# A change to a kernel

A Trainium2 kernel in raw Bass for eight cores. Each change is traced through the code before it is run; then its result is given, and at the end why.

## The inputs

From the reference program:

~~~python
kernel_name = 'mk_recurrent_d1_jaxref_1024_415e88'
~~~

The reference program's inputs, by name, type and shape, before any split over the cores:

~~~text
L0_attn_x: float32 [8, 4096, 1024]
L0_attn_W_qkv: float32 [1024, 3072]
L0_attn_b_qkv: float32 [3072]
L0_attn_ln_w: float32 [1024]
L0_attn_ln_b: float32 [1024]
L0_ffn_wqkv: float32 [2, 1024, 1536]
L0_ffn_q_scale: float32 [2, 64]
L0_ffn_k_scale: float32 [2, 64]
L0_ffn_wo: float32 [2, 512, 1024]
L0_ffn_ln_g: float32 [2, 1024]
L0_ffn_ln_b: float32 [2, 1024]
L0_ffn_w1: float32 [2, 1024, 5460]
L0_ffn_b1: float32 [2, 5460]
L0_ffn_w2: float32 [2, 2730, 1024]
L0_ffn_b2: float32 [2, 1024]
~~~

## The kernel

This version passes the check below. Parts that the changes do not touch are left out, as marked.

~~~python
import numpy as np
import ml_dtypes
import concourse.bass as bass
import concourse.mybir as mybir
from concourse.bass_utils import run_bass_kernel_spmd
from contextlib import ExitStack
F32 = mybir.dt.float32
BF16 = mybir.dt.bfloat16
AF = mybir.ActivationFunctionType
ALU = mybir.AluOpType
AX = mybir.AxisListType
NT = 4096
D = 1024
NKC = 8
WIN = 512
NW = NT // WIN
HEADS = 8
DH = 64
HID = 2730
PAIRS = 22
NTC = 8
NSTEP = 2 * NW
BF = ml_dtypes.bfloat16
def _host_consts():
# ... lines 25 to 27 left out
    half = np.arange(0, DH, 2, dtype=np.float64)
# ... lines 29 to 32 left out
    base = (half + 0.4 * DH) / (1.4 * DH)
    power = (t - NT // 2) / float(WIN // 2)
    scale = base[None, :] ** power[:, None]
    scale = np.concatenate([scale, scale], axis=-1)
# ... lines 37 to 41 left out
    jj = np.arange(128)[:, None]
# ... lines 43 to 45 left out
    past = np.where(jj >= r, 1.0, 0.0)
    fut = np.where(jj <= r, 1.0, 0.0)
    c["mask_pf"] = np.concatenate([past, fut], axis=1).astype(BF)
    c["eps_col"] = np.full((128, 1), 1.0e-5, np.float32)
    return c
# ... lines 51 to 57 stand in the diff
                                                         (128, D)))
    p["bqv_bc"] = rep(bq[2048:3072])
    p["lnw_bc"] = rep(inputs["L0_attn_ln_w"])
    p["lnb_bc"] = rep(inputs["L0_attn_ln_b"])
    wqkv = np.asarray(inputs["L0_ffn_wqkv"], np.float32)
    p["wqkv"] = np.ascontiguousarray(
# ... lines 64 to 125 left out
def fill_edges(n):
    per = [80 // (4 * nch(n))] * (4 * nch(n)) if 0 <= n < NSTEP else []
# ... lines 128 to 130 left out
        e.append(e[-1] + x)
    return e
# ... lines 133 to 143 stand in the diff
    dr = {}
# ... lines 145 to 151 stand in the diff
        ("qk_sc", [128, 2 * 4 * DH], F32), ("cols", [128, NCOLS], F32),
        ("ident_bf", [128, 128], BF16), ("ones_mean", [128, 128], BF16),
        ("tabs", [NW, 128, 4 * 4 * DH], F32),
        ("mask_band", [128, 384], F32), ("mask_pf", [128, 256], BF16),
        ("eps_col", [128, 1], F32),
    ]:
# ... lines 158 to 165 stand in the diff
        return nc.alloc_sbuf_tensor_at(name, shape, dtype, offset=base + off)
    def sem(name):
        return es.enter_context(nc.semaphore(name))
    yl = at("yl", [128, 4, NT], BF16, 0)
    yh = at("yh", [128, 4, NW, WIN + 1], BF16, 32768)
    o = 65600
    ident = at("ident", [128, 128], BF16, o)
    ones_m = at("ones_m", [128, 128], BF16, o + 256)
    mask_pf = at("c_mask_pf", [128, 256], BF16, o + 512)
    eps = at("c_eps", [128, 1], F32, o + 1024)
# ... lines 176 to 180 left out
    p2 = o + 3968
    R2 = p2
    W = [at(f"W{i}", [128, 8, 512], BF16, R2 + 8192 * i) for i in range(2)]
# ... lines 184 to 212 left out
    junk = at("p1junk", [128, D], BF16, o)
    xn_sb = [at(f"p1xn{i}", [128, D], BF16, o + 2048 + 2048 * i) for i in range(4)]
    x_sb = [at(f"p1x{i}", [128, D], F32, o + 10240 + 4096 * i) for i in range(8)]
    st = {nm: at(f"p1{nm}", [128, 32], F32, o + 43008 + 128 * i)
          for i, nm in enumerate(("s1", "s2", "nm", "m2", "var", "nb"))}
    ps2 = ExitStack()
# ... lines 219 to 260 stand in the diff
    d_c1 = [sem(f"d_c1{i}") for i in range(6)]
    d_c2 = [sem(f"d_c2{i}") for i in range(2)]
    d_wo = sem("d_wo")
    d_x = [sem(f"d_x{i}") for i in range(8)]
    p1_sq, p1_s1, p1_var, p1_ex, p1_nb, p1_xn, p1_tr, p1_ev = [
        sem(n) for n in ("p1_sq", "p1_s1", "p1_var", "p1_ex", "p1_nb", "p1_xn", "p1_tr", "p1_ev")]
    d_W = [sem(f"d_W{i}") for i in range(2)]
    d_tab = sem("d_tab")
    d_w1 = [sem(f"d_w1{i}") for i in range(4)]
    d_w2 = [sem(f"d_w2{i}") for i in range(2)]
    (pe_a, pe_t, pe_w1, pe_s, pe_pv, pe_wo, pe_st, pe_w2) = [sem(n) for n in (
        "pe_a", "pe_t", "pe_w1", "pe_s", "pe_pv", "pe_wo", "pe_st", "pe_w2")]
    (a_sq, a_cp, a_v, a_rs, a_ge, a_ex, a_dn, a_ysq, a_ln, a_h2) = [sem(n) for n in (
        "a_sq", "a_cp", "a_v", "a_rs", "a_ge", "a_ex", "a_dn", "a_ysq", "a_ln", "a_h2")]
    (v_ss, v_mx, v_ra, v_qn, v_tr, v_ff, v_mk, v_o, v_y, v_yc, v_ln, v_e, v_f, v_c0) = [
# ... lines 276 to 291 stand in the diff
    def flat(t):
        a = t[:]
        if len(a.shape) == 2:
            return a
        if len(a.shape) == 3:
# ... lines 297 to 306 left out
    def ntok(kc, t0, n):
        return ycur(kc, t0 // WIN, t0 % WIN, n)
# ... lines 309 to 317 left out
    def sp_W(sp, n, r):
# ... lines 319 to 327 left out
        sp.dma_start(out=flat(W[r % 2]), in_=dr["wqks"][n // NW, r]).then_inc(d_W[r % 2], 16)
    def sp_tab(sp, n):
        if n:
            sp.wait_ge(p_t2, n * 16)
        sp.dma_start(out=flat(tab), in_=dr["tabs"][n % NW]).then_inc(d_tab, 16)
    def sp_w1(sp, s, k):
# ... lines 334 to 338 left out
        sp.dma_start(out=flat(w1sl[K % 4]), in_=dr["w1s"][s // NW, k]).then_inc(d_w1[K % 4], 16)
    def sp_w2(sp, s, c):
        C = s * 8 + c
# ... lines 342 to 345 left out
        sp.dma_start(out=flat(w2sl[C % 2]), in_=dr["w2s"][s // NW, c]).then_inc(d_w2[C % 2], 16)
    def sp_prog(sp):
        for it in range(32):
            if it >= 8:
                sp.wait_ge(p1_xn, it - 7)
            sp.dma_start(out=x_sb[it % 8][:], in_=dr["x"][it * 128:(it + 1) * 128, :]
                         ).then_inc(d_x[it % 8], 16)
        sp_W(sp, 0, 0)
# ... lines 354 to 363 stand in the diff
                if s >= 0:
                    for k in range(4, 10):
                        sp_w1(sp, s, k)
# ... lines 367 to 372 stand in the diff
                for c in range(2):
                    sp_w2(sp, s, c)
            if n < NSTEP:
# ... lines 376 to 380 left out
            if n + 1 < NSTEP:
                sp_tab(sp, n + 1)
                sp_W(sp, n + 1, 0)
                sp_W(sp, n + 1, 1)
            if s >= 0:
# ... lines 386 to 425 stand in the diff
        pl.dma_start(out=flat(wo_sb), in_=dr["wo"][l]).then_inc(d_wo, 16)
    def pool_cast(pl, i):
        if i < 3:
            pl.dma_start(out=dr["wqks"][1, i], in_=dr["wqkv"][1, i]).then_inc(d_l1, 16)
        elif i < 9:
            a, b = (i - 3) * 4, min(PAIRS, (i - 2) * 4)
            pl.dma_start(out=dr["w1s"][1, a:b].rearrange("k p f -> (k p) f"),
                         in_=dr["w1"][1, a:b].rearrange("k p f -> (k p) f")).then_inc(d_l1, 16)
        elif i < 11:
            a = (i - 9) * 4
            pl.dma_start(out=dr["w2s"][1, a:a + 4].rearrange("k p f -> (k p) f"),
# ... lines 437 to 445 stand in the diff
        for r in range(3):
            pl.dma_start(out=dr["wqks"][0, r], in_=dr["wqkv"][0, r]).then_inc(d_cq, 16)
        pool_wo(pl, 0)
        for g in range(6):
            a, b = g * 4, min(PAIRS, g * 4 + 4)
            pl.dma_start(out=dr["w1s"][0, a:b].rearrange("k p f -> (k p) f"),
# ... lines 452 to 459 left out
        pl.memset(yh[:, :, 0, 0:1], 0.0).then_inc(ini, 1)
        pl.wait_ge(d_const, NCONST)
        for s in range(-1, NSTEP):
            n = s + 1
            if n >= NSTEP:
                break
# ... lines 466 to 474 stand in the diff
                pl.tensor_tensor(out=tab[:, i], in0=tab[:, i],
                                 in1=qk_sc[:, l, i, :].unsqueeze(1).to_broadcast([128, 4, DH]),
                                 op=ALU.mult).then_inc(p_tab, 1)
            pl.wait_ge(p_tab, 4 * n + 4)
            for i in range(8):
                I = n * 8 + i
                q4 = qc[i % 2][:].rearrange("p (h t c) -> p h t c", t=2, c=32)
# ... lines 482 to 487 left out
                pl.tensor_tensor(out=t1[:].rearrange("p (h d) -> p h d", d=DH),
                                 in0=qc[i % 2][:].rearrange("p (h d) -> p h d", d=DH),
                                 in1=ta.unsqueeze(1).to_broadcast([128, 8, DH]),
                                 op=ALU.mult).then_inc(p_t1, 1)
                for t in range(2):
                    pl.tensor_tensor(out=t4[:, :, t, :], in0=q4[:, :, 1 - t, :],
                                     in1=tb[:, 32 * t:32 * t + 32].unsqueeze(1)
                                     .to_broadcast([128, 8, 32]),
                                     op=ALU.mult).then_inc(p_t2, 1)
            for j, kc in enumerate(LN_POOL):
# ... lines 498 to 501 left out
                if j >= 2:
                    pl.wait_ge(a_h2, n * 8 + LN_ORDER.index(LN_POOL[j - 2]) + 1)
                pl.tensor_tensor(out=e[:], in0=hv(kc, n % NW, 0, 512), in1=rs[:],
                                 op=ALU.mult).then_inc(p_e, 1)
# ... lines 506 to 529 stand in the diff
        if k < 2:
            if s:
                pe.wait_ge(v_yc, s * 8 - 1 if k == 0 else s * 8)
        else:
            pe.wait_ge(v_ff, K - 1)
        for ga in range(2):
            if k == 0 and ga == 1 and s:
                pe.wait_ge(v_yc, s * 8)
            for j, kc in enumerate(LN_ORDER):
                if k == 0 and ga == 0:
                    pe.wait_ge(a_h2, s * 8 + j + 1)
                mm = pe.matmul(out=PS[:, 2 * (k % 2) + ga, :],
                               lhsT=w1sl[K % 4][:, kc, ga * 128:(ga + 1) * 128],
                               rhs=h2n[:, kc, :], start=(j == 0), stop=(j == 7))
            mm.then_inc(pe_w1, 1)
    def pe_unit(pe, n, u):
        r, tt = divmod(u, 4)
# ... lines 547 to 549 left out
        if u == 0:
            pe.wait_ge(a_h2, n * 8)
# ... lines 552 to 557 left out
        for kc in range(NKC):
            mm = pe.matmul(out=PS[:, 4 + u % 3, :], lhsT=hv(kc, w, tt * 128, 128),
                           rhs=W[r % 2][:, kc, :], start=(kc == 0), stop=(kc == NKC - 1))
        mm.then_inc(pe_a, 1)
    def pe_tr(pe, n, i):
        I = n * 8 + i
# ... lines 564 to 566 left out
        for p in range(4):
            mm = pe.matmul(out=PS[:, 7, p * 128:(p + 1) * 128],
# ... lines 569 to 604 left out
    def pe_fill(pe, s, a, b):
        for m in range(a, b):
            c, fk = divmod(m, PAIRS)
            C = s * 8 + c
# ... lines 609 to 633 left out
        for kc in range(NKC):
# ... lines 635 to 640 left out
    def pe_prog(pe):
        pe.wait_ge(d_const, NCONST)
        for it in range(32):
# ... lines 644 to 646 left out
            for kc in range(NKC):
                mm = pe.matmul(out=PS[:, 2 * (it % 4) + kc // 4, (kc % 4) * 128:(kc % 4) * 128 + 128],
                               lhsT=xn_sb[it % 4][:, kc * 128:(kc + 1) * 128], rhs=ident[:],
                               start=True, stop=True)
            mm.then_inc(p1_tr, 1)
# ... lines 652 to 654 left out
        for s in range(-1, NSTEP):
# ... lines 656 to 686 left out
                pe_fill(pe, s, e[J + 2], e[J + 3])
            pe_stats(pe, n)
# ... lines 689 to 755 stand in the diff
            I = n * 8 + u
            act.wait_ge(pe_a, n * 12 + u + 1)
# ... lines 758 to 761 left out
            act.activation(out=sqb[u % 2][:], in_=S, func=AF.Square).then_inc(a_sq, 1)
# ... lines 763 to 765 left out
        else:
            tt = u - 8
# ... lines 768 to 770 left out
            dst = vt[(n % 2) * 4 + tt][:].rearrange("p g (b d) -> p g b d", d=DH)
# ... lines 772 to 774 left out
    def act_rs(act, n, b):
        B = 2 * n + b
        act.wait_ge(v_mx, B + 1)
        act.activation(out=ss[:, b], in_=ss[:, b], func=AF.Ln).then_inc(a_rs, 1)
        act.wait_ge(a_rs, 2 * B + 1)
        act.activation(out=ss[:, b], in_=ss[:, b], func=AF.Exp, scale=-0.5).then_inc(a_rs, 1)
    def act_pair(act, s, k):
# ... lines 782 to 785 left out
        act.activation(out=gel[k % 2][:], in_=PS[:, 2 * (k % 2), :], func=AF.Gelu,
                       bias=b1_c(s // NW, 0, k)).then_inc(a_ge, 1)
    def act_chunk(act, n, j):
# ... lines 789 to 797 left out
        act.activation(out=pT[(p % 2) * 5 + ci][:, :, a:e], in_=PS[:, b:b + 2, a:e], func=AF.Exp,
                       bias=negm[:, n // NW:n // NW + 1], scale=8.0).then_inc(a_ex, 1)
# ... lines 800 to 812 left out
        for kc in range(NKC):
# ... lines 814 to 824 left out
        for j, kc in enumerate(LN_ORDER):
# ... lines 826 to 837 left out
    def act_prog(act):
        act.wait_ge(d_const, NCONST)
        act.wait_ge(ini, 12)
        act.mul(out=negm[:], in_=negm[:], mul=-8.0).then_inc(ini, 1)
        for g in range(9):
            if g < 8:
                for it in range(4 * g, 4 * g + 4):
# ... lines 845 to 847 left out
                    act.activation(out=junk[:], in_=x_sb[it % 8][:], func=AF.Square,
                                   accum_out=st["s2"][:, it:it + 1]).then_inc(p1_sq, 1)
            if g >= 1:
                act.wait_ge(p1_nb, g)
                for it in range(4 * g - 4, 4 * g):
                    if it >= 4:
                        act.wait_ge(p1_tr, it - 3)
                    act.activation(out=xn_sb[it % 4][:], in_=x_sb[it % 8][:], func=AF.Identity,
                                   scale=st["var"][:, it:it + 1], bias=st["nb"][:, it:it + 1]
                                   ).then_inc(p1_xn, 1)
            if g < 8:
                gs = slice(4 * g, 4 * g + 4)
                act.wait_ge(p1_var, 3 * g + 3)
                act.activation(out=st["var"][:, gs], in_=st["var"][:, gs], func=AF.Ln,
                               bias=eps[:]).then_inc(p1_ex, 1)
                act.wait_ge(p1_ex, 2 * g + 1)
                act.activation(out=st["var"][:, gs], in_=st["var"][:, gs], func=AF.Exp,
                               scale=-0.5).then_inc(p1_ex, 1)
        act.wait_ge(ini, 13)
        for s in range(-1, NSTEP):
# ... lines 868 to 879 left out
            for j in range(4 * N):
                p, ci = divmod(j, N)
                act_chunk(act, n, j)
                if p and ci == N - 1:
                    act_den(act, n, p - 1)
# ... lines 885 to 938 stand in the diff
            dve.wait_ge(pe_w1, 2 * K + 2)
            dve.wait_ge(a_ge, K + 1)
            if k == 0 and s:
                dve.wait_ge(pe_w2, s * 8)
            dve.scalar_tensor_tensor(out=ffn[:, k, :], in0=PS[:, 2 * (k % 2) + 1, :],
                                     scalar=b1_c(s // NW, 1, k), in1=gel[k % 2][:],
                                     op0=ALU.add, op1=ALU.mult).then_inc(v_ff, 1)
# ... lines 946 to 992 left out
        (m0, m1), (c0, c1) = chunks_of(n)[ci][2:4]
# ... lines 994 to 1006 left out
    def dve_yc(dve, s, c):
        l, w = divmod(s, NW)
        C = s * 8 + c
# ... lines 1010 to 1016 left out
        kc = LN_DVE[i]
# ... lines 1018 to 1025 left out
    def dve_prog(dve):
# ... lines 1027 to 1037 left out
        for g in range(9):
# ... lines 1039 to 1045 left out
                dve.tensor_scalar(out=st["nm"][:, gs], in0=st["s1"][:, gs], scalar1=-1.0 / D,
                                  scalar2=0.0, op0=ALU.mult, op1=ALU.add).then_inc(p1_var, 1)
                dve.wait_ge(p1_var, 3 * g + 1)
                dve.tensor_mul(out=st["m2"][:, gs], in0=st["nm"][:, gs], in1=st["nm"][:, gs]
                               ).then_inc(p1_var, 1)
                dve.wait_ge(p1_var, 3 * g + 2)
                dve.wait_ge(p1_sq, 4 * g + 4)
                dve.scalar_tensor_tensor(out=st["var"][:, gs], in0=st["s2"][:, gs],
                                         scalar=1.0 / D, in1=st["m2"][:, gs], op0=ALU.mult,
                                         op1=ALU.subtract).then_inc(p1_var, 1)
            if g >= 1:
                for it in range(4 * g - 4, 4 * g):
                    dve.wait_ge(p1_tr, it + 1)
                    w, t0 = it // 4, (it % 4) * 128
                    for hl in range(2):
                        src = PS[:, 2 * (it % 4) + hl, :].rearrange("p (g t) -> p g t", t=128)
                        dst = (yl[:, :, it * 128:it * 128 + 128] if hl == 0
                               else yh[:, :, w, 1 + t0:1 + t0 + 128])
                        ev = dve.tensor_copy(out=dst, in_=src)
# ... lines 1065 to 1074 left out
        c0 = 1
        for s in range(-1, NSTEP):
# ... lines 1077 to 1088 left out
            for j in range(4 * N):
# ... lines 1090 to 1093 left out
                if s >= 0:
                    for c in groups_done(n, j):
                        dve.wait_ge(v_c0, c0)
# ... lines 1097 to 1101 left out
                    dve_yc(dve, s, c)
            dve_o(dve, n, 3)
            if s >= 0:
# ... lines 1105 to 1111 stand in the diff
                dve.tensor_tensor(out=y, in0=y, in1=PS[:, 2 + c % 2, :], op=ALU.add
                                  ).then_inc(v_y, 1)
            if s >= 0:
# ... lines 1115 to 1130 left out
            if s >= 0 and s % NW < NW - 1:
                dve.wait_ge(p_e, n * 3 + 3)
                dve.wait_ge(pe_st, n * 8 + 8)
                dve.wait_ge(v_yc, s * 8 + 8)
                dve_col0(dve, s % NW)
# ... lines 1136 to 1196 stand in the diff
    block.vector(dve_prog)
    block.gpsimd(pool_prog)
# ... lines 1199 to 1206 left out
def kernel(**inputs):
# ... lines 1208 to 1210 left out
    base = {}
# ... lines 1212 to 1223 left out
~~~

## The check

Each version is built for the chip and then run in the instruction-level simulator with its race detector on. The run must end, and the outputs must be finite and agree with the reference within bounds. A version can fail by a data race, a semaphore race, a deadlock, NaN or inf, wrong values, a read of memory that it has not written, or a refusal by the build. The simulator fills memory that was never written with NaN and refuses most reads of bytes that still belong to an earlier tile.

## Change 1, to the kernel above

~~~diff
--- before.py
+++ after.py
@@ -51,7 +51,9 @@
 def _pack_params(inputs):
     p = {}
     p["x_full"] = np.ascontiguousarray(inputs["L0_attn_x"], dtype=np.float32)
-    p["W_qkv"] = np.ascontiguousarray(inputs["L0_attn_W_qkv"], dtype=np.float32)
+    Wq = np.asarray(inputs["L0_attn_W_qkv"], np.float32)
+    p["W_qkv"] = np.ascontiguousarray(
+        Wq.reshape(8, 128, 3, D).transpose(2, 1, 0, 3).reshape(3, 128, 8 * D))
     bq = np.asarray(inputs["L0_attn_b_qkv"], dtype=np.float32)
     p["bqkv_cols"] = np.ascontiguousarray(bq[0:2048].reshape(16, 128).T)
     rep = lambda a: np.ascontiguousarray(np.broadcast_to(np.asarray(a, np.float32).reshape(1, D),
@@ -133,11 +135,20 @@
 def groups_done(n, pos):
     e = fill_edges(n)
     return [c for c in range(8) if e[pos] < 22 * (c + 1) <= e[pos + 1]]
-def nbands(tc):
-    return max(0, tc * 4 - 2)
-def bands(tc):
-    jjs = [j for j in range(tc * 4 - 2, tc * 4 + 2) if 0 <= j < 32]
-    return jjs + ([30, 31] if tc == NTC - 1 else [])
+PV_AT = {}
+S_AT = {}
+for _tc in range(NTC):
+    _tiles = [j for j in range(_tc * 4 - 2, _tc * 4 + 2) if j >= 0] + ([30, 31] if _tc == 7 else [])
+    for _i, _j in enumerate(_tiles):
+        S_AT[_tc * 24 + 17 + _i] = _j
+        PV_AT[(_tc + 1) * 24 + 1 + 4 * _i] = _j
+NG = 9 * 24 + 12
+def last_s(it):
+    g = [G for G, j in PV_AT.items() if j == it][0] + 1
+    return max([j + 1 for G, j in S_AT.items() if G < g])
+def t_before(jj):
+    g = [G for G, j in S_AT.items() if j == jj][0]
+    return max([j + 1 for G, j in PV_AT.items() if G + 1 <= g] + [0])
 def build_program():
     nc = bass.Bass("TRN2", target_bir_lowering=False)
     es = ExitStack()
@@ -145,7 +156,7 @@
     dr["x"] = nc.dram_tensor("x", [NT, D], F32, kind="ExternalInput").ap()
     dr["out"] = nc.dram_tensor("out", [NT, D], F32, kind="ExternalOutput").ap()
     for nm, shp, dt in [
-        ("W_qkv", [D, 3 * D], F32), ("bqkv_cols", [128, 16], F32),
+        ("W_qkv", [3, 128, 8 * D], F32), ("bqkv_cols", [128, 16], F32),
         ("bqv_bc", [128, D], F32), ("lnw_bc", [128, D], F32), ("lnb_bc", [128, D], F32),
         ("wqkv", [2, 3, 128, 4096], F32), ("wo", [2, 128, 4096], F32),
         ("w1", [2, PAIRS, 128, 2048], F32), ("w2", [2, 8, 128, PAIRS * 128], F32),
@@ -158,8 +169,8 @@
         dr[nm] = nc.dram_tensor(nm, shp, dt, kind="ExternalInput").ap()
     dr["w1s"] = nc.dram_tensor("w1s", [2, PAIRS, 128, 2048], BF16, kind="Internal").ap()
     dr["w2s"] = nc.dram_tensor("w2s", [2, 8, 128, PAIRS * 128], BF16, kind="Internal").ap()
-    dr["wqs"] = nc.dram_tensor("wqs", [D, 3 * D], BF16, kind="Internal").ap()
-    dr["xnTd"] = nc.dram_tensor("xnTd", [NKC, 128, NT], BF16, kind="Internal").ap()
+    dr["wqs"] = nc.dram_tensor("wqs", [3, 128, 8 * D], BF16, kind="Internal").ap()
+    dr["xnTd"] = nc.dram_tensor("xnTd", [NTC, 128, NKC, 512], BF16, kind="Internal").ap()
     dr["wqks"] = nc.dram_tensor("wqks", [2, 3, 128, 4096], BF16, kind="Internal").ap()
     base = -(-nc.sbuf_base // 32) * 32
     def at(name, shape, dtype, off):
@@ -219,42 +230,29 @@
     PS = ps2.enter_context(nc.psum_tensor("ps", [128, 8, 512], F32))
     ps2.close()
     ps3s = ExitStack()
-    ps3 = [ps3s.enter_context(nc.psum_tensor(f"ps3_{i}", [128, 512], F32)) for i in range(7)]
-    ps_tb3 = ps3s.enter_context(nc.psum_tensor("ps_tb3", [128, 1024], BF16))
+    for i in range(7):
+        ps3s.enter_context(nc.psum_tensor(f"ps_low{i}", [128, 512], F32))
+    T16 = ps3s.enter_context(nc.psum_tensor("ps_t16", [128, 1024], BF16))
     ps3s.close()
-    p3o = [p2]
-    def sb3(name, shape, dtype):
-        t = at(name, shape, dtype, p3o[0])
-        n = 4 if dtype == F32 else 2
-        for d in shape[1:]:
-            n *= d
-        p3o[0] += -(-n // 32) * 32
-        return t
-    lnw_bc = sb3("lnw_b", [128, 1024], F32)
-    lnb_bc = sb3("lnb_b", [128, 1024], F32)
-    bv_bc = sb3("bv_b", [128, 1024], F32)
-    mask_band = sb3("c_mask_band", [128, 384], F32)
-    bqkv_cols = sb3("c_bqkv_cols", [128, 16], F32)
-    x2_sb = [sb3(f"p3x2_{i}", [128, D], F32) for i in range(4)]
-    junk3 = sb3("p3junk", [128, D], BF16)
-    xnT2 = [[sb3(f"p3xnT{par}_{kc}", [128, 512], BF16) for kc in range(NKC)]
-            for par in range(2)]
-    qT3 = [sb3(f"p3qT{kc}", [128, 768], BF16) for kc in range(NKC)]
-    kT3 = [sb3(f"p3kT{kc}", [128, 768], BF16) for kc in range(NKC)]
-    v3 = [sb3(f"p3v{s}", [128, 1024], BF16) for s in range(8)]
-    wslab = [sb3(f"p3ws{i}", [128, 512], BF16) for i in range(8)]
-    vslab = [sb3(f"p3vs{i}", [128, 1024], BF16) for i in range(3)]
-    sT3 = [sb3(f"p3sT{i}", [128, 384], BF16) for i in range(4)]
-    s_nat = [sb3(f"p3sn{i}", [128, 1024], BF16) for i in range(2)]
-    t_half = sb3("p3th", [128, 512], BF16)
-    tmp3 = sb3("p3tmp", [128, 512], BF16)
-    g_sb = sb3("p3g", [128, 1024], BF16)
-    sg_sb = sb3("p3sg", [128, 1024], BF16)
-    out_sb = [sb3(f"p3out{i}", [128, D], F32) for i in range(2)]
-    osq = [sb3(f"osq{i}", [128, 1], F32) for i in range(2)]
-    orow = {nm: sb3(f"p3o{nm}", [128, 1], F32)
-            for nm in ("s1", "s1b", "mean", "m2", "var")}
-    assert base + p3o[0] <= nc.sbuf_usable_end
+    W3 = at("W3", [128, 3, NKC, D], BF16, R2)
+    xnT = [at(f"xnT{i}", [128, NKC, 512], BF16, R2 + 49152 + 8192 * i) for i in range(2)]
+    qT3 = at("qT3", [128, NKC, 768], BF16, R2 + 65536)
+    assert R2 + 77824 == o
+    kT3 = at("kT3", [128, NKC, 768], BF16, o)
+    v3 = [at(f"v3_{i}", [128, D], BF16, o + 12288 + 2048 * i) for i in range(8)]
+    sT3 = [at(f"sT3_{i}", [128, 384], BF16, o + 28672 + 768 * i if i < 5 else 65600 + 256)
+           for i in range(6)]
+    lnw_bc = at("lnw_b", [128, D], F32, o + 32512)
+    lnb_bc = at("lnb_b", [128, D], F32, o + 36608)
+    bv_bc = at("bv_b", [128, D], F32, o + 40704)
+    x2 = [at(f"x2_{i}", [128, D], F32, o + 44800 + 4096 * i) for i in range(3)]
+    sn = [at(f"sn{i}", [128, D], BF16, o + 57088 + 2048 * i) for i in range(2)]
+    g_sb = [at(f"g_sb{i}", [128, D], BF16, o + 61184 + 2048 * i) for i in range(2)]
+    ost = {nm: [at(f"o{nm}{i}", [128, 1], F32, 65600 + 1120 + 64 * i2 + 32 * i) for i in range(2)]
+           for i2, nm in enumerate(("s1", "s2", "mean", "m2", "var"))}
+    assert base + o + 65280 <= nc.sbuf_usable_end
+    mask_band = at("c_mask_band", [128, 384], F32, 65600 + 1664)
+    bqkv_cols = at("c_bqkv_cols", [128, 16], F32, 65600 + 3712)
     d_const, ini, d_spill, d_l1, d_wqs = [
         sem(n) for n in ("d_const", "ini", "d_spill", "d_l1", "d_wqs")]
     d_cq = sem("d_cq")
@@ -276,16 +274,15 @@
         sem(n) for n in ("v_ss", "v_mx", "v_ra", "v_qn", "v_tr", "v_ff", "v_mk", "v_o", "v_y",
                          "v_yc", "v_ln", "v_e", "v_f", "v_c0")]
     (p_tab, p_t1, p_t2, p_e, p_f) = [sem(n) for n in ("p_tab", "p_t1", "p_t2", "p_e", "p_f")]
-    d_row3 = sem("d_row3")
+    d_row3, d_mb = sem("d_row3"), sem("d_mb")
+    d_W3 = [sem(f"d_W3{i}") for i in range(3)]
     d_xn3 = [sem(f"d_xn3{i}") for i in range(2)]
-    d_x2 = [sem(f"d_x2{i}") for i in range(4)]
-    d_ws = [sem(f"d_ws{i}") for i in range(8)]
-    d_v3 = [sem(f"d_v3{i}") for i in range(3)]
-    d_out = [sem(f"d_out{i}") for i in range(2)]
-    (pe_q3, a_q3, pe_v3, v_v3, pe_bs, v_sT, pe_o3, a_os, ln_o, v_th, p_m3, p_a3,
-     pe_tb, a_si, v_sg, v_out) = [sem(n) for n in (
-         "pe_q3", "a_q3", "pe_v3", "v_v3", "pe_bs", "v_sT", "pe_o3", "a_os", "ln_o",
-         "v_th", "p_m3", "p_a3", "pe_tb", "a_si", "v_sg", "v_out")]
+    d_x2 = [sem(f"d_x2{i}") for i in range(3)]
+    d_out = [sem(f"d_out{i}") for i in range(3)]
+    (pe_q3, a_q3, v_v3, pe_bs, v_sT, pe_o3, v_s1, a_s2, v_st, a_st, v_sn, p_m3, p_a3,
+     pe_tb, a_si, v_out) = [sem(n) for n in (
+         "pe_q3", "a_q3", "v_v3", "pe_bs", "v_sT", "pe_o3", "v_s1", "a_s2", "v_st", "a_st",
+         "v_sn", "p_m3", "p_a3", "pe_tb", "a_si", "v_out")]
     CONSTS = [(ident, "ident_bf"), (ones_m, "ones_mean"), (mask_pf, "mask_pf"),
               (eps, "eps_col"), (cols, "cols"), (qk_sc, "qk_sc")]
     NCONST = 16 * len(CONSTS)
@@ -354,10 +351,11 @@
         sp_W(sp, 0, 1)
         sp_tab(sp, 0)
         sp.wait_ge(p1_ev, 32)
-        for kc in range(4):
-            sp.dma_start(out=dr["xnTd"][kc], in_=yl[:, kc, :]).then_inc(d_spill, 16)
-            sp.dma_start(out=dr["xnTd"][4 + kc].rearrange("p (w t) -> p w t", w=NW),
-                         in_=yh[:, kc, :, 1:WIN + 1]).then_inc(d_spill, 16)
+        for w in range(NW):
+            sp.dma_start(out=dr["xnTd"][w, :, 0:4, :], in_=yl[:, :, w * WIN:(w + 1) * WIN]
+                         ).then_inc(d_spill, 16)
+            sp.dma_start(out=dr["xnTd"][w, :, 4:8, :], in_=yh[:, :, w, 1:WIN + 1]
+                         ).then_inc(d_spill, 16)
         for s in range(-1, NSTEP):
             n = s + 1
             if n < NSTEP:
@@ -367,6 +365,19 @@
                 sp_W(sp, n, 2)
                 if n == NW:
                     sp.wait_ge(d_l1, 16 * 11)
+            else:
+                sp.wait_ge(a_h2, NSTEP * 8)
+                sp.wait_ge(d_spill, 256)
+                sp.wait_ge(d_wqs, 48)
+                sp.dma_start(out=W3[:, 0].rearrange("p k f -> p (k f)"), in_=dr["wqs"][0]
+                             ).then_inc(d_W3[0], 16)
+                for i in range(2):
+                    sp.dma_start(out=xnT[i][:], in_=dr["xnTd"][i]).then_inc(d_xn3[i], 16)
+                sp.dma_start(out=mask_band[:], in_=dr["mask_band"]).then_inc(d_mb, 16)
+                sp.dma_start(out=bqkv_cols[:], in_=dr["bqkv_cols"]).then_inc(d_mb, 16)
+                for r in range(1, 3):
+                    sp.dma_start(out=W3[:, r].rearrange("p k f -> p (k f)"), in_=dr["wqs"][r]
+                                 ).then_inc(d_W3[r], 16)
             if s >= 0:
                 for k in range(10 if n < NSTEP else 4, PAIRS):
                     sp_w1(sp, s, k)
@@ -386,40 +397,29 @@
                 for c in range(6, 8):
                     sp_w2(sp, s, c)
         sp.wait_ge(v_yc, 128)
-        sp.wait_ge(d_wqs, 128)
-        sp.wait_ge(d_row3, 80)
-        for kc in range(1, NKC, 2):
-            sp.dma_start(out=xnT2[0][kc][:], in_=dr["xnTd"][kc, :, 0:512]
-                         ).then_inc(d_xn3[0], 16)
-        for tc in range(NTC):
-            for g in range(4):
-                for kc in range(NKC):
-                    n = tc * 32 + g * 8 + kc
-                    if n >= 8:
-                        sp.wait_ge(pe_q3, n - 7)
-                    sp.dma_start(out=wslab[kc][:],
-                                 in_=dr["wqs"][kc * 128:(kc + 1) * 128, g * 512:(g + 1) * 512]
-                                 ).then_inc(d_ws[kc], 16)
-            for n in range(tc * 16, tc * 16 + 16):
-                if n >= 3:
-                    sp.wait_ge(pe_v3, n - 2)
-                kc = n % 8
-                sp.dma_start(out=vslab[n % 3][:],
-                             in_=dr["wqs"][kc * 128:(kc + 1) * 128, 2048:3072]
-                             ).then_inc(d_v3[n % 3], 16)
-            if tc + 1 < NTC:
-                if tc >= 1:
-                    sp.wait_ge(pe_v3, tc * 16)
-                for kc in range(1, NKC, 2):
-                    sp.dma_start(out=xnT2[(tc + 1) % 2][kc][:],
-                                 in_=dr["xnTd"][kc, :, (tc + 1) * 512:(tc + 2) * 512]
-                                 ).then_inc(d_xn3[(tc + 1) % 2], 16)
-            for it in bands(tc):
-                sp.wait_ge(v_out, it + 1)
-                sp.dma_start(out=dr["out"][it * 128:(it + 1) * 128, :], in_=out_sb[it % 2][:]
-                             ).then_inc(d_out[it % 2], 16)
-        sp.wait_ge(d_out[0], 16 * 16)
-        sp.wait_ge(d_out[1], 16 * 16)
+        for t, nm in [(bv_bc, "bqv_bc"), (lnw_bc, "lnw_bc"), (lnb_bc, "lnb_bc")]:
+            sp.dma_start(out=t[:], in_=dr[nm]).then_inc(d_row3, 16)
+        for it in range(3):
+            sp.dma_start(out=x2[it][:], in_=dr["x"][it * 128:(it + 1) * 128, :]
+                         ).then_inc(d_x2[it], 16)
+        for G in range(NG):
+            tc, g = divmod(G, 24)
+            if g == 4 and 1 <= tc < NTC - 1:
+                sp.wait_ge(pe_q3, tc * 24)
+                sp.dma_start(out=xnT[(tc + 1) % 2][:], in_=dr["xnTd"][tc + 1]
+                             ).then_inc(d_xn3[(tc + 1) % 2], 16)
+            it = PV_AT.get(G - 9)
+            if it is not None:
+                sp.wait_ge(v_out, 2 * it + 2)
+                sp.dma_start(out=dr["out"][it * 128:(it + 1) * 128, :], in_=x2[it % 3][:]
+                             ).then_inc(d_out[it % 3], 16)
+            it = PV_AT.get(G - 12)
+            if it is not None and it + 3 < 32:
+                sp.wait_ge(d_out[it % 3], 16 * (it // 3 + 1))
+                sp.dma_start(out=x2[it % 3][:], in_=dr["x"][(it + 3) * 128:(it + 4) * 128, :]
+                             ).then_inc(d_x2[it % 3], 16)
+        for i in range(3):
+            sp.wait_ge(d_out[i], 16 * len(range(i, 32, 3)))
     def pool_wo(pl, l):
         if l:
             pl.wait_ge(pe_wo, 64)
@@ -437,9 +437,7 @@
                          in_=dr["w2"][1, a:a + 4].rearrange("k p f -> (k p) f")
                          ).then_inc(d_l1, 16)
         else:
-            kc = i - 11
-            pl.dma_start(out=dr["wqs"][kc * 128:(kc + 1) * 128, :],
-                         in_=dr["W_qkv"][kc * 128:(kc + 1) * 128, :]).then_inc(d_wqs, 16)
+            pl.dma_start(out=dr["wqs"][i - 11], in_=dr["W_qkv"][i - 11]).then_inc(d_wqs, 16)
     def pool_prog(pl):
         for t, nm in CONSTS:
             pl.dma_start(out=flat(t), in_=dr[nm]).then_inc(d_const, 16)
@@ -466,9 +464,9 @@
             l = n // NW
             if n == NW:
                 pool_wo(pl, 1)
-            if 1 <= n <= 10:
+            if 1 <= n <= 7:
                 pool_cast(pl, 2 * n - 2)
-                if 2 * n - 1 < 19:
+                if 2 * n - 1 < 14:
                     pool_cast(pl, 2 * n - 1)
             pl.wait_ge(d_tab, 16 * (n + 1))
             for i in range(4):
@@ -506,24 +504,14 @@
                 pl.wait_ge(p_e, J + 1)
                 pl.tensor_tensor(out=e[:], in0=e[:], in1=nb[:], op=ALU.subtract
                                  ).then_inc(p_f, 1)
-        pl.wait_ge(v_yc, 128)
-        for t, nm in [(lnw_bc, "lnw_bc"), (lnb_bc, "lnb_bc"), (bv_bc, "bqv_bc"),
-                      (mask_band, "mask_band"), (bqkv_cols, "bqkv_cols")]:
-            pl.dma_start(out=t[:], in_=dr[nm]).then_inc(d_row3, 16)
-        pl.wait_ge(d_row3, 80)
+        pl.wait_ge(d_row3, 48)
         for it in range(32):
-            for half in range(2):
-                n = it * 2 + half
-                hs = slice(half * 512, (half + 1) * 512)
-                pl.wait_ge(v_th, n + 1)
-                if n:
-                    pl.wait_ge(p_a3, n)
-                pl.tensor_mul(out=tmp3[:], in0=t_half[:], in1=lnw_bc[:, hs]).then_inc(p_m3, 1)
-                pl.wait_ge(p_m3, n + 1)
-                if it >= 2:
-                    pl.wait_ge(v_sg, it - 1)
-                pl.tensor_add(out=s_nat[it % 2][:, hs], in0=tmp3[:], in1=lnb_bc[:, hs]
-                              ).then_inc(p_a3, 1)
+            pl.wait_ge(v_sn, it + 1)
+            pl.tensor_tensor(out=sn[it % 2][:], in0=sn[it % 2][:], in1=lnw_bc[:], op=ALU.mult
+                             ).then_inc(p_m3, 1)
+            pl.wait_ge(p_m3, it + 1)
+            pl.tensor_tensor(out=sn[it % 2][:], in0=sn[it % 2][:], in1=lnb_bc[:], op=ALU.add
+                             ).then_inc(p_a3, 1)
     def pe_pair(pe, s, k):
         K = s * PAIRS + k
         pe.wait_ge(d_w1[K % 4], 16 * (K // 4 + 1))
@@ -689,67 +677,77 @@
             if s >= 0:
                 pe_fill(pe, s, e[J + 3], e[J + 4])
         pe.wait_ge(v_yc, 128)
-        pe.wait_ge(d_row3, 80)
-        for tc in range(NTC):
-            xnT = xnT2[tc % 2]
-            pe.wait_ge(d_xn3[tc % 2], 128 * (tc // 2 + 1))
-            for g in range(4):
-                if g == 0 and tc:
-                    pe.wait_ge(v_v3, tc * 8)
-                if g:
-                    pe.wait_ge(a_q3, (tc * 4 + g) * 16)
+        for G in range(NG):
+            tc, g = divmod(G, 24)
+            if tc < NTC:
+                pe_proj(pe, tc, g)
+            if G in PV_AT:
+                pe_pv3(pe, PV_AT[G])
+            if G - 1 in PV_AT:
+                pe_t3(pe, PV_AT[G - 1])
+            if G in S_AT:
+                pe_s3(pe, S_AT[G])
+    def pe_proj(pe, tc, g):
+        r, m = divmod(g, 8)
+        n = tc * 24 + g
+        if m == 0 and tc == 0:
+            pe.wait_ge(d_W3[r], 16)
+        if g == 0:
+            pe.wait_ge(d_xn3[tc % 2], 16 * (tc // 2 + 1))
+        if n >= 3:
+            tcp, gp = divmod(n - 3, 24)
+            if gp < 16:
+                pe.wait_ge(a_q3, tcp * 16 + gp + 1)
+            else:
+                pe.wait_ge(v_v3, tcp * 8 + gp - 15)
+        for kc in range(NKC):
+            if r < 2:
+                mm = pe.matmul(out=PS[:, n % 3, :], lhsT=W3[:, r, kc, m * 128:(m + 1) * 128],
+                               rhs=xnT[tc % 2][:, kc, :], start=(kc == 0), stop=(kc == NKC - 1))
+            else:
+                mm = pe.matmul(out=PS[:, n % 3, :],
+                               lhsT=xnT[tc % 2][:, kc, (m // 2) * 128:(m // 2) * 128 + 128],
+                               rhs=W3[:, 2, kc, (m % 2) * 512:(m % 2) * 512 + 512],
+                               start=(kc == 0), stop=(kc == NKC - 1))
+        mm.then_inc(pe_q3, 1)
+    def pe_s3(pe, jj):
+        nb3 = min(3, 32 - jj)
+        b0 = jj % 6
+        first = min(nb3, 6 - b0)
+        pe.wait_ge(a_q3, 16 * (min(jj + 2, 31) // 4 + 1))
+        if jj:
+            pe.wait_ge(v_sT, jj)
+        if t_before(jj):
+            pe.wait_ge(a_si, t_before(jj))
+        for c0, c1, q0 in ((0, first, b0), (first, nb3, 0)):
+            if c0 < c1:
                 for kc in range(NKC):
-                    pe.wait_ge(d_ws[kc], 16 * (tc * 4 + g + 1))
-                    for mi in range(4):
-                        mm = pe.matmul(out=ps3[mi][:], lhsT=wslab[kc][:, mi * 128:(mi + 1) * 128],
-                                       rhs=xnT[kc][:], start=(kc == 0), stop=(kc == NKC - 1))
-                    mm.then_inc(pe_q3, 1)
-            for wv in range(2):
-                if wv == 0:
-                    pe.wait_ge(a_q3, (tc * 4 + 4) * 16)
-                else:
-                    pe.wait_ge(v_v3, tc * 8 + 4)
-                for kc in range(NKC):
-                    n = tc * 16 + wv * 8 + kc
-                    pe.wait_ge(d_v3[n % 3], 16 * (n // 3 + 1))
-                    for tt in (wv * 2, wv * 2 + 1):
-                        for half in range(2):
-                            mm = pe.matmul(out=ps3[(tt % 2) * 2 + half][:],
-                                           lhsT=xnT[kc][:, tt * 128:(tt + 1) * 128],
-                                           rhs=vslab[n % 3][:, half * 512:(half + 1) * 512],
-                                           start=(kc == 0), stop=(kc == NKC - 1))
-                    mm.then_inc(pe_v3, 1)
-            for jj in bands(tc):
-                W = min(384, NT - jj * 128)
-                if jj:
-                    pe.wait_ge(v_sT, jj)
-                for bi in range((W + 127) // 128):
-                    ib = jj + bi
-                    for kc in range(NKC):
-                        mm = pe.matmul(out=ps3[4][:, bi * 128:bi * 128 + 128],
-                                       lhsT=kT3[kc][:, (jj % 6) * 128:(jj % 6) * 128 + 128],
-                                       rhs=qT3[kc][:, (ib % 6) * 128:(ib % 6) * 128 + 128],
-                                       start=(kc == 0), stop=(kc == NKC - 1))
-                mm.then_inc(pe_bs, 1)
-                if jj:
-                    pe.wait_ge(v_th, jj * 2)
-                pe.wait_ge(v_sT, jj + 1)
-                pe.wait_ge(v_v3, tc * 8 + 8)
-                jts = [j for j in range(jj - 2, jj + 1) if j >= 0]
-                for half in range(2):
-                    for i, j2 in enumerate(jts):
-                        off = (jj - j2) * 128
-                        mm = pe.matmul(out=ps3[5 + half][:], lhsT=sT3[j2 % 4][:, off:off + 128],
-                                       rhs=v3[j2 % 8][:, half * 512:(half + 1) * 512],
-                                       start=(i == 0), stop=(i == len(jts) - 1))
-                mm.then_inc(pe_o3, 1)
-                if jj:
-                    pe.wait_ge(a_si, jj)
-                for kc in range(NKC):
-                    tr = pe.transpose(out=ps_tb3[:, kc * 128:(kc + 1) * 128],
-                                      in_=ntok(kc, jj * 128, 128),
-                                      identity=ident[:])
-                tr.then_inc(pe_tb, 1)
+                    mm = pe.matmul(out=PS[:, 7, c0 * 128:c1 * 128],
+                                   lhsT=kT3[:, kc, b0 * 128:b0 * 128 + 128],
+                                   rhs=qT3[:, kc, q0 * 128:(q0 + c1 - c0) * 128],
+                                   start=(kc == 0), stop=(kc == NKC - 1))
+        mm.then_inc(pe_bs, 1)
+    def pe_pv3(pe, it):
+        jts = [j for j in range(it - 2, it + 1) if j >= 0]
+        pe.wait_ge(v_sT, it + 1)
+        pe.wait_ge(v_v3, 2 * it + 2)
+        if it >= 2:
+            pe.wait_ge(v_sn, it - 1)
+        for half in range(2):
+            for i, j in enumerate(jts):
+                mm = pe.matmul(out=PS[:, 3 + 2 * (it % 2) + half, :],
+                               lhsT=sT3[j % 6][:, (it - j) * 128:(it - j) * 128 + 128],
+                               rhs=v3[j % 8][:, half * 512:(half + 1) * 512],
+                               start=(i == 0), stop=(i == len(jts) - 1))
+        mm.then_inc(pe_o3, 1)
+    def pe_t3(pe, it):
+        if it:
+            pe.wait_ge(a_si, it)
+        pe.wait_ge(v_sT, last_s(it))
+        for kc in range(NKC):
+            tr = pe.transpose(out=T16[:, kc * 128:(kc + 1) * 128], in_=ntok(kc, it * 128, 128),
+                              identity=ident[:])
+        tr.then_inc(pe_tb, 1)
     def act_unit(act, n, u):
         S = PS[:, 4 + u % 3, :]
         if u < 8:
@@ -885,54 +883,47 @@
             act_den(act, n, 3)
             act_ln(act, n)
         act.wait_ge(v_yc, 128)
-        act.wait_ge(d_row3, 80)
-        for kc in range(0, NKC, 2):
-            act.dma_start(out=xnT2[0][kc][:], in_=dr["xnTd"][kc, :, 0:512]).then_inc(d_xn3[0], 16)
-        for tc in range(NTC):
-            for g in range(4):
-                act.wait_ge(pe_q3, tc * 32 + g * 8 + 8)
-                if nbands(tc) and g == 0:
-                    act.wait_ge(pe_bs, nbands(tc))
-                for mi in range(4):
-                    m = g * 4 + mi
-                    dst = qT3[m] if m < 8 else kT3[m - 8]
-                    for q4 in range(4):
-                        cb = (tc * 4 + q4) % 6
-                        act.activation(out=dst[:, cb * 128:(cb + 1) * 128],
-                                       in_=ps3[mi][:, q4 * 128:(q4 + 1) * 128],
-                                       func=AF.Identity, bias=bqkv_cols[:, m:m + 1]
-                                       ).then_inc(a_q3, 1)
-            if tc + 1 < NTC:
-                act.wait_ge(pe_v3, max(1, tc) * 16)
-                for kc in range(0, NKC, 2):
-                    act.dma_start(out=xnT2[(tc + 1) % 2][kc][:],
-                                  in_=dr["xnTd"][kc, :, (tc + 1) * 512:(tc + 2) * 512]
-                                  ).then_inc(d_xn3[(tc + 1) % 2], 16)
-            for it in bands(tc):
-                if it >= 4:
-                    act.wait_ge(v_out, it - 3)
-                act.dma_start(out=x2_sb[it % 4][:], in_=dr["x"][it * 128:(it + 1) * 128, :]
-                              ).then_inc(d_x2[it % 4], 16)
-                act.wait_ge(pe_o3, it + 1)
-                if it:
-                    act.wait_ge(ln_o, 9 * (it - 1) + 4)
-                for half in range(2):
-                    if it * 2 + half:
-                        act.wait_ge(a_os, it * 2 + half)
-                    act.activation(out=junk3[:, 0:512], in_=ps3[5 + half][:], func=AF.Square,
-                                   accum_out=osq[half][:]).then_inc(a_os, 1)
-                act.wait_ge(ln_o, 9 * it + 4)
-                act.mul(out=orow["mean"][:], in_=orow["s1"][:], mul=1.0 / D).then_inc(ln_o, 1)
-                act.wait_ge(ln_o, 9 * it + 5)
-                act.activation(out=orow["m2"][:], in_=orow["mean"][:], func=AF.Square
-                               ).then_inc(ln_o, 1)
-                act.wait_ge(ln_o, 9 * it + 7)
-                act.activation(out=orow["var"][:], in_=orow["var"][:], func=AF.Sqrt,
-                               bias=eps[:]).then_inc(ln_o, 1)
+        act.wait_ge(d_mb, 32)
+        for G in range(NG):
+            tc, g = divmod(G, 24)
+            if tc < NTC and g < 16:
+                act_q3(act, tc, g)
+            if G - 2 in PV_AT:
+                it = PV_AT[G - 2]
+                act.wait_ge(v_s1, it + 1)
+                if it >= 2:
+                    act.wait_ge(v_out, 2 * it - 3)
+                act.activation(out=sn[it % 2][:].rearrange("p (h f) -> p h f", h=2),
+                               in_=PS[:, 3 + 2 * (it % 2):5 + 2 * (it % 2), :], func=AF.Square,
+                               accum_out=ost["s2"][it % 2][:]).then_inc(a_s2, 1)
+            if G - 3 in PV_AT:
+                it = PV_AT[G - 3]
                 act.wait_ge(pe_tb, it + 1)
-                if it:
-                    act.wait_ge(v_sg, it)
-                act.activation(out=g_sb[:], in_=ps_tb3[:], func=AF.Silu).then_inc(a_si, 1)
+                if it >= 2:
+                    act.wait_ge(v_out, 2 * it - 3)
+                act.activation(out=g_sb[it % 2][:], in_=T16[:], func=AF.Silu).then_inc(a_si, 1)
+            if G - 4 in PV_AT:
+                it = PV_AT[G - 4]
+                var = ost["var"][it % 2]
+                act.wait_ge(v_st, 3 * it + 3)
+                act.activation(out=var[:], in_=var[:], func=AF.Ln, bias=eps[:]).then_inc(a_st, 1)
+                act.wait_ge(a_st, 2 * it + 1)
+                act.activation(out=var[:], in_=var[:], func=AF.Exp, scale=-0.5).then_inc(a_st, 1)
+    def act_q3(act, tc, g):
+        n = tc * 24 + g
+        r, m = divmod(g, 8)
+        b0 = (tc * 4) % 6
+        dst = qT3 if r == 0 else kT3
+        act.wait_ge(pe_q3, n + 1)
+        if g == 0 and tc:
+            act.wait_ge(pe_bs, tc * 4 - 2)
+        first = min(4, 6 - b0)
+        for c0, c1, q0 in ((0, first, b0), (first, 4, 0)):
+            if c0 < c1:
+                ev = act.activation(out=dst[:, m, q0 * 128:(q0 + c1 - c0) * 128],
+                                    in_=PS[:, n % 3, c0 * 128:c1 * 128], func=AF.Identity,
+                                    bias=bqkv_cols[:, g:g + 1])
+        ev.then_inc(a_q3, 1)
     def dve_slot(dve, s, n, k):
         if s >= 0:
             K = s * PAIRS + k
@@ -1105,7 +1096,7 @@
                 for c in groups_done(n, J + 1):
                     dve_yc(dve, s, c)
             if n == 0:
-                dve.wait_ge(d_spill, 128)
+                dve.wait_ge(d_spill, 256)
             for c in range(NKC):
                 y = ycur(c, n % NW, 0, 512)
                 dve.wait_ge(pe_wo, n * 8 + c + 1)
@@ -1136,61 +1127,69 @@
                 c0 += 1
                 dve.wait_ge(v_c0, c0)
         dve.wait_ge(v_yc, 128)
-        dve.wait_ge(d_row3, 80)
-        for tc in range(NTC):
-            for wv in range(2):
-                dve.wait_ge(pe_v3, tc * 16 + wv * 8 + 8)
-                if nbands(tc):
-                    dve.wait_ge(pe_o3, nbands(tc))
-                for tt in (wv * 2, wv * 2 + 1):
-                    for half in range(2):
-                        hs = slice(half * 512, (half + 1) * 512)
-                        dve.tensor_add(out=v3[(tc * 4 + tt) % 8][:, hs],
-                                       in0=ps3[(tt % 2) * 2 + half][:], in1=bv_bc[:, hs]
-                                       ).then_inc(v_v3, 1)
-            for it in bands(tc):
-                W = min(384, NT - it * 128)
-                dve.wait_ge(pe_bs, it + 1)
+        dve.wait_ge(d_mb, 32)
+        dve.wait_ge(d_row3, 48)
+        for G in range(NG):
+            tc, g = divmod(G, 24)
+            if tc < NTC and g >= 16:
+                m = g - 16
+                n = tc * 24 + g
+                tile = tc * 4 + m // 2
+                dve.wait_ge(pe_q3, n + 1)
+                if tile >= 8:
+                    dve.wait_ge(pe_o3, tile - 5)
+                hs = slice((m % 2) * 512, (m % 2) * 512 + 512)
+                dve.tensor_tensor(out=v3[tile % 8][:, hs], in0=PS[:, n % 3, :], in1=bv_bc[:, hs],
+                                  op=ALU.add).then_inc(v_v3, 1)
+            if G in S_AT:
+                jj = S_AT[G]
+                wd = min(384, NT - jj * 128)
+                dve.wait_ge(pe_bs, jj + 1)
+                if jj >= 6:
+                    dve.wait_ge(pe_o3, jj - 3)
+                dve.tensor_tensor(out=sT3[jj % 6][:, 0:wd], in0=PS[:, 7, 0:wd],
+                                  in1=mask_band[:, 0:wd], op=ALU.mult).then_inc(v_sT, 1)
+            if G - 1 in PV_AT:
+                it = PV_AT[G - 1]
+                i = it % 2
+                dve.wait_ge(pe_o3, it + 1)
                 if it >= 2:
-                    dve.wait_ge(pe_o3, it - 1)
-                dve.tensor_mul(out=sT3[it % 4][:, 0:W], in0=ps3[4][:, 0:W],
-                               in1=mask_band[:, 0:W]).then_inc(v_sT, 1)
-                base = 9 * it
-                dve.wait_ge(a_os, 2 * it + 2)
-                if it:
-                    dve.wait_ge(ln_o, base)
-                dve.reduce_sum(out=orow["s1"][:], in_=ps3[5][:], axis=AX.X).then_inc(ln_o, 1)
-                dve.reduce_sum(out=orow["s1b"][:], in_=ps3[6][:], axis=AX.X).then_inc(ln_o, 1)
-                dve.wait_ge(ln_o, base + 2)
-                dve.tensor_add(out=orow["s1"][:], in0=orow["s1"][:], in1=orow["s1b"][:]
-                               ).then_inc(ln_o, 1)
-                dve.wait_ge(ln_o, base + 3)
-                dve.tensor_add(out=orow["s1b"][:], in0=osq[0][:], in1=osq[1][:]).then_inc(ln_o, 1)
-                dve.wait_ge(ln_o, base + 6)
-                dve.scalar_tensor_tensor(out=orow["var"][:], in0=orow["s1b"][:], scalar=1.0 / D,
-                                         in1=orow["m2"][:], op0=ALU.mult, op1=ALU.subtract
-                                         ).then_inc(ln_o, 1)
-                dve.wait_ge(ln_o, base + 8)
-                dve.reciprocal(out=orow["var"][:], in_=orow["var"][:]).then_inc(ln_o, 1)
-                dve.wait_ge(ln_o, base + 9)
-                for half in range(2):
-                    n = it * 2 + half
-                    if n:
-                        dve.wait_ge(p_m3, n)
-                    dve.tensor_scalar(out=t_half[:], in0=ps3[5 + half][:],
-                                      scalar1=orow["mean"][:], scalar2=orow["var"][:],
-                                      op0=ALU.subtract, op1=ALU.mult).then_inc(v_th, 1)
-                dve.wait_ge(p_a3, 2 * it + 2)
+                    dve.wait_ge(v_sn, it - 1)
+                dve.reduce_sum(out=ost["s1"][i][:], in_=PS[:, 3 + 2 * i:5 + 2 * i, :], axis=AX.XY
+                               ).then_inc(v_s1, 1)
+                dve.wait_ge(v_s1, it + 1)
+                dve.tensor_scalar(out=ost["mean"][i][:], in0=ost["s1"][i][:], scalar1=1.0 / D,
+                                  scalar2=0.0, op0=ALU.mult, op1=ALU.add).then_inc(v_st, 1)
+                dve.wait_ge(v_st, 3 * it + 1)
+                dve.tensor_mul(out=ost["m2"][i][:], in0=ost["mean"][i][:], in1=ost["mean"][i][:]
+                               ).then_inc(v_st, 1)
+            if G - 3 in PV_AT:
+                it = PV_AT[G - 3]
+                i = it % 2
+                dve.wait_ge(a_s2, it + 1)
+                dve.wait_ge(v_st, 3 * it + 2)
+                dve.scalar_tensor_tensor(out=ost["var"][i][:], in0=ost["s2"][i][:],
+                                         scalar=1.0 / D, in1=ost["m2"][i][:], op0=ALU.mult,
+                                         op1=ALU.subtract).then_inc(v_st, 1)
+            if G - 5 in PV_AT:
+                it = PV_AT[G - 5]
+                i = it % 2
+                dve.wait_ge(a_st, 2 * it + 2)
+                dve.tensor_scalar(out=sn[i][:].rearrange("p (h f) -> p h f", h=2),
+                                  in0=PS[:, 3 + 2 * i:5 + 2 * i, :],
+                                  scalar1=ost["mean"][i][:], scalar2=ost["var"][i][:],
+                                  op0=ALU.subtract, op1=ALU.mult).then_inc(v_sn, 1)
+            if G - 9 in PV_AT:
+                it = PV_AT[G - 9]
+                i = it % 2
+                dve.wait_ge(p_a3, it + 1)
                 dve.wait_ge(a_si, it + 1)
-                if it:
-                    dve.wait_ge(v_out, it)
-                dve.tensor_mul(out=sg_sb[:], in0=s_nat[it % 2][:], in1=g_sb[:]).then_inc(v_sg, 1)
-                dve.wait_ge(v_sg, it + 1)
-                dve.wait_ge(d_x2[it % 4], 16 * (it // 4 + 1))
-                if it >= 2:
-                    dve.wait_ge(d_out[it % 2], 16 * (it // 2))
-                dve.tensor_add(out=out_sb[it % 2][:], in0=x2_sb[it % 4][:], in1=sg_sb[:]
-                               ).then_inc(v_out, 1)
+                dve.tensor_tensor(out=sn[i][:], in0=sn[i][:], in1=g_sb[i][:], op=ALU.mult
+                                  ).then_inc(v_out, 1)
+                dve.wait_ge(v_out, 2 * it + 1)
+                dve.wait_ge(d_x2[it % 3], 16 * (it // 3 + 1))
+                dve.tensor_tensor(out=x2[it % 3][:], in0=x2[it % 3][:], in1=sn[i][:], op=ALU.add
+                                  ).then_inc(v_out, 1)
     block = es.enter_context(nc.Block())
     block.tensor(pe_prog)
     block.scalar(act_prog)
~~~

### Trace

1. Hunks in order. `W_qkv` is repacked to [3,128,8192]. `S_AT`/`PV_AT`/`last_s`/`t_before` replace `bands`. `wqs` and `xnTd` get new DRAM shapes. The phase 3 buffers are laid out again: `W3`, `xnT`, `qT3`, `kT3`, `v3`, six `sT3`, three `x2`, two each of `sn` and `g_sb`, with `T16` in PSUM bank 7. The semaphores are redone. The spill becomes 16 DMAs. SP preloads at n=16 and gets a new output loop. Pool casts shrink to 14, and the Pool affine becomes two ops per tile. The PE, ACT and DVE phase 3 programs are rewritten over G = 0..227.

2. Repack and DMA shapes. `reshape(8,128,3,D).transpose(2,1,0,3)` gives [r,p,kc,f] = W[kc*128+p, r*D+f]. `W3[:, r, kc, f]` reads it in that order. The spill writes `xnTd[w, :, 0:4, :]` from [128,4,512], and `xnT[i]` loads [128,8,512]. Sixteen spills raise `d_spill` to 256, which both visible waits name. Casts 11 to 13 are issued for n = 6 and 7, so `d_wqs` reaches 48. These agree.

3. Is SBUF reuse safe? `W3[:,0]` covers R2..R2+16384, exactly the two `W` slots. The wait `a_h2 >= 128` follows the last `pe_unit`. The owners of R2+16384..R2+65536, and of the bytes under `mask_band` and `bqkv_cols`, are in left-out lines, so that part is not decided here. The `sT3` slot at 65600+256 spans 256..1024, which is `ones_m` plus `mask_pf`. It is written only after `v_yc >= 128`. `ident` and `eps` stay.

4. Projection banks, n%3. For n=3, PE waits on n-3=0: `a_q3 >= 1`. For n=19 it waits on n=16 (gp=16): `v_v3 >= 1`. For n=24 it waits on 21: `v_v3 >= 6`. ACT increments once per call, on the last activation; the Trainium skill's PSUM page says the ScalarE queue is strict FIFO. The counts fit.

5. Q/K ring of six tiles. For tc=1, b0=4: two tiles go to slots 4 and 5, two to slots 0 and 1. ACT waits `pe_bs >= tc*4-2` = 2, and S(0), S(1) are the last readers of slots 0 and 1. For tc=7 the wait is 26, so S(25) is done. Good.

6. Bank 7 is shared by S and by the transposes. At the same G, `pe_t3` runs before `pe_s3`. `t_before` counts PV G+1 <= g and waits `a_si`; `last_s` counts S with G < g and waits `v_sT`. Both directions are guarded.

7. PV banks 3,4 and 5,6. `pe_pv3` waits `v_sn >= it-1` before rewriting the pair. The DVE reduce precedes the ACT Square through `v_s1`, and Square precedes the DVE normalise through `a_s2`, `v_st` and `a_st`. No two engines meet in a bank.

8. Who may write `sn` while an earlier tile still reads it? Readers of `sn[i]` for tile it on DVE: the multiply makes `v_out` 2it+1, then the add into `x2` reads `in1=sn[i][:]` and makes it 2it+2. The next writer is ACT: `act.wait_ge(v_out, 2 * it - 3)`, then Square with `out=sn[it % 2]`. For it=4 the wait is 5. The counts are: tile 0 gives 1,2; tile 1 gives 3,4; tile 2's multiply gives 5 and its add gives 6. So the wait admits Square(4) into `sn[0]` before add(2) has read it.

9. Does another wait order them? PV_AT: tiles 0,1 at 25,29; tiles 2..5 at 49,53,57,61. For it=2, DVE's reduce is at G=50, well after add(0) at G=34, so `v_s1 >= 3` covers it. For it=4, reduce is at G=58. Add(2) is also at G=58 (49+9), and the block `if G - 1 in PV_AT` stands before `if G - 9 in PV_AT`. So `v_s1 >= 5` is signalled before add(2). `act_q3` at G=59 waits only on `pe_q3`. PE's recent DVE waits (`v_sn >= 3` at PV(4), `v_sT`) also precede add(2). Nothing orders add(2)'s read with Square(4)'s write. The same happens for tile 5 against tile 3, and in later groups. For `g_sb`, 2it-3 is right, since only the multiply reads it.

10. `x2` and the output. DVE's add ends at `v_out` 2it+2, and SP waits for that before the store. The reload of the slot waits `d_out[it%3] >= 16*(it//3+1)`. The final waits are 11, 11 and 10 stores. Each slot has one DMA in flight per semaphore.

11. The `sT3` ring of six near the end. DVE at `S_AT` waits `pe_o3 >= jj-3`. Trip jj=6: S at 65, needs PV(2) at 49. Trip jj=29: S at 188, needs PV(25) at 181. Trip jj=30: the tc=7 list is 26..31, so S(30) is at 168+17+4 = 189, and slot 0 needs PV(26). PV(26) is at 8*24+1 = 193. DVE stops at G=189 on `pe_o3 >= 27`. PE at G=190 reaches `pe_s3(31)`, which waits `v_sT >= 31`, and that increment is DVE's product for jj=30. PE cannot reach G=193. This is a cycle, independent of timing.

12. Operands. `AX.XY` over [128,2,512] keeps a [128,1] result, a two-bank PSUM read has one PSUM input, and Pool touches only SBUF. The printed layout ends at the assertion o+65280, whose base is unseen. No refusal is evident.

13. Weighing: two faults. The tile 4 access in steps 8 and 9 comes at G about 59, long before the cycle at G=189/190. The cycle is certain on every schedule. The unordered pair is also fixed by the code, although its actual overlap depends on timing: ACT first awaits projection 59, so the add may often have finished. A detector that follows the wait's threshold of 5 reports it whatever the timing, and stops the run before the stall. The forecast is a data race on `sn` first, with the deadlock at the last chunk as the alternative.

Verdict before the run: it fails with a data race (chance of passing: 3 in 100).

### Result

The version failed with a data race.

~~~text
RaceCondition: Single-core race (core 0)
READ(sn0_155) without proper synchronization with prior op WRITE(sn0_155) which is Activation instruction #1702, but this READ is only synchronized with Activation instructions through #1699.
Prior Instruction I-23364 : ACT Activation out=[dt.bfloat16@sn0_155_set:[[1024, 128], [1, 1024]], dt.float32@os20_161_set:[[1, 128], [1, 1]]] in=[dt.float32@ps_set+1536:[[4096, 128], [1, 1024]], 0, 1, 0] func=ActivationFunctionType.Square  update:S[a_s2]++1
Current Instruction I-28642 : DVE TensorTensor out=[dt.float32@x2_2_154_set:[[1024, 128], [1, 1024]]] in=[dt.float32@x2_2_154_set:[[1024, 128], [1, 1024]], dt.bfloat16@sn0_155_set:[[1024, 128], [1, 1024]]] op=AluOpType.add  update:S[v_out]++1
~~~

## Trying a fix

Steps 8 and 9 found it: #1702 is Square(4) into `sn0`, I-28642 is add(2) into `x2_2`, and `2 * it - 3` stops one `v_out` short; `2 * it - 2` includes that add. Step 11's cycle for jj=30 remains, so S(30) and S(31) move behind PV(26) and PV(27).

~~~diff
--- before.py
+++ after.py
@@ -141,5 +141,5 @@
     _tiles = [j for j in range(_tc * 4 - 2, _tc * 4 + 2) if j >= 0] + ([30, 31] if _tc == 7 else [])
     for _i, _j in enumerate(_tiles):
-        S_AT[_tc * 24 + 17 + _i] = _j
+        S_AT[_tc * 24 + 17 + _i if _i < 4 else (_tc + 1) * 24 + 4 * _i - 13] = _j
         PV_AT[(_tc + 1) * 24 + 1 + 4 * _i] = _j
 NG = 9 * 24 + 12
@@ -893,5 +893,5 @@
                 act.wait_ge(v_s1, it + 1)
                 if it >= 2:
-                    act.wait_ge(v_out, 2 * it - 3)
+                    act.wait_ge(v_out, 2 * it - 2)
                 act.activation(out=sn[it % 2][:].rearrange("p (h f) -> p h f", h=2),
                                in_=PS[:, 3 + 2 * (it % 2):5 + 2 * (it % 2), :], func=AF.Square,
~~~

Add(it-2) sits at DVE's PV(it)+1 and Square(it) at ACT's PV(it)+2, so the new wait closes no cycle. S(30) at 195 and S(31) at 199 follow PV(26) at 193 and PV(27) at 197 and precede PV(30) at 209. `t_before` gives 27 and 28, served by Silu at 196 and 200. `last_s` follows the table. Left-out buffer owners and the numerical result remain the risk, and neither looks large. Chance of passing: 87 in 100.

The patched version passed the check.

The run confirms that both faults are gone together; neither hunk was tested alone, and the patched version was not run on a chip. The patch cures them, giving up Square's overlap with the add and the early S(30) and S(31). A separate Square scratch should also remove the race on `sn`, though not the deadlock; it was not tried.

"Add(it-2) sits at DVE's PV(it)+1" is false in general: add(4) is at 66, PV(6)+1 is 74. It is never later, so the conclusion stands.

## Why change 1 failed

The rule, from the code, is that a write into a reused slot must be ordered after the slot's last reader. Before the change Square wrote `junk3`, which nothing read, and the product went to `sg_sb`, so no statistics write met the add's input.

The second rule is that a ring's wait must not need work that another engine issues only after the waiting product. Before the change `bands` issued each tile's S and PV together, so the order never ran ahead of the four `sT3` slots.

The Trainium skill's overview says engines run in parallel and synchronize only through semaphores, so a chip could add Square's values to `x2` (not run).

The trace in hindsight. Steps 8 and 9 decided it.

Step 11's second fault was not reached by the failing run. Recounted from the code, it stands. The patched version ran to its end with S(30) at G=195 and S(31) at G=199, so it does not have this stall.

Steps 3 and 12 left matters open: older owners of the overlaid SBUF, on unprinted lines, and the value of the allocation base. The patched version keeps that layout, so the check accepted both there.

To carry over. When a scratch output is moved into a double-buffered tile whose semaphore counts several operations per tile, check that the writer's threshold is at least the count left by the last reader of that slot. If another wait is meant to cover it, check on the engine's program order that its increment comes after that reader.
